# A change to a kernel

A Trainium2 kernel in Tile for eight cores. Each change is traced through the code before it is run; then its result is given, and at the end why.

## The inputs

From the reference program:

~~~python
kernel_name = 'mk_adj_ffn_d2_adj_r2_a02c66'
~~~

The reference program's inputs, by name, type and shape, before any split over the cores:

~~~text
x: bfloat16 [128, 64, 128]
adj: bfloat16 [128, 64, 64]
L0_gnn_W: bfloat16 [128, 128]
L0_gnn_a: bfloat16 [256, 1]
L0_ffn_Wr: bfloat16 [128, 8]
L0_ffn_W1s: bfloat16 [128, 512]
L0_ffn_b1s: bfloat16 [512]
L0_ffn_W2s: bfloat16 [512, 128]
L0_ffn_b2s: bfloat16 [128]
L0_ffn_W1p: bfloat16 [8, 128, 512]
L0_ffn_b1p: bfloat16 [8, 512]
L0_ffn_W2p: bfloat16 [8, 512, 128]
L0_ffn_b2p: bfloat16 [8, 128]
L1_gnn_W_t: bfloat16 [128, 128]
L1_gnn_b_t: bfloat16 [128]
L1_gnn_W_h: bfloat16 [128, 128]
L1_gnn_theta: bfloat16 [128, 128]
L1_ffn_Wg: bfloat16 [128, 8]
L1_ffn_bg: bfloat16 [8]
L1_ffn_W1: bfloat16 [8, 128, 256]
L1_ffn_b1: bfloat16 [8, 256]
L1_ffn_W2: bfloat16 [8, 256, 128]
L1_ffn_b2: bfloat16 [8, 128]
~~~

## The kernel

This version passes the check below.

~~~python
from contextlib import ExitStack
from concourse import mybir
from concourse.masks import make_identity
BF = mybir.dt.bfloat16
F32 = mybir.dt.float32
ACT = mybir.ActivationFunctionType
ALU = mybir.AluOpType
AX = mybir.AxisListType
ENG = mybir.EngineType
D = 128
GR = [(0, 2), (2, 4), (6, 2)]
TIE = 2.0 ** -20
def input_shard_spec():
    ax = ("core_a", "core_b", "hbm")
    return {"x": (ax, None, None), "adj": (ax, None, None)}
class Weaver:
    def __init__(self):
        self.flags = {}
        self.now = 0.0
    def set(self, flag, lat=0.0):
        self.flags[flag] = self.now + lat
    def run(self, streams):
        st = [[t, i, g, None] for i, (t, g) in enumerate(streams)]
        while st:
            ready = []
            for s in st:
                if s[3] is None:
                    ready.append((s[0], s[1], s))
                elif s[3] in self.flags:
                    ready.append((max(s[0], self.flags[s[3]]), s[1], s))
            assert ready, [s[3] for s in st]
            t, _, s = min(ready, key=lambda r: r[:2])
            self.now = max(self.now, t)
            s[3] = None
            try:
                y = next(s[2])
            except StopIteration:
                st.remove(s)
                continue
            if isinstance(y, str):
                s[0], s[3] = t, y
            else:
                s[0] = t + y
def kernel(tc, ins, outs):
    nc = tc.nc
    out = outs[0]
    with ExitStack() as es:
        cp = es.enter_context(tc.sbuf_pool(name="const", bufs=1))
        hp = es.enter_context(tc.sbuf_pool(name="hid", bufs=3))
        tp = es.enter_context(tc.sbuf_pool(name="tmp", bufs=3))
        pu = es.enter_context(tc.psum_pool(name="pu", bufs=2))
        pd = es.enter_context(tc.psum_pool(name="pd", bufs=2))
        pm = es.enter_context(tc.psum_pool(name="pm", bufs=2))
        es.enter_context(tc.manual_schedule(engines={ENG.PE, ENG.Activation, ENG.DVE, ENG.Pool, ENG.SP}))
        def cst(shape, dt, name):
            return cp.tile(shape, dt, name=name)
        def pmt(shape, dt):
            return pm.tile(shape, dt, name="mm")
        x_v = ins["x"].rearrange("(k b) t d -> (b t) k d", b=2)
        adj_v = ins["adj"].rearrange("(k b) i j -> (b i) k j", b=2)
        adj_b = ins["adj"].rearrange("(k b) i j -> b i k j", b=2)
        x_sb = cst([128, 8, D], BF, "x")
        adj_sb = cst([128, 8, 64], BF, "adj")
        A_bd = cst([128, 8, 128], BF, "Abd")
        W_sb = cst([128, D], BF, "W0")
        a_sb = cst([128, 2], BF, "a0")
        Wr_sb = cst([128, 8], BF, "Wr")
        b1raw = cst([52, 128], BF, "b1raw")
        b2cat = cst([9, D], BF, "b2cat")
        W1 = cst([128, 9, 512], BF, "W1")
        W2 = cst([128, 9, 4, D], BF, "W2")
        G3 = cst([128, 3, D], BF, "G3")
        bt = cst([1, D], BF, "bt")
        Wg_sb = cst([128, 8], BF, "Wg")
        bg = cst([1, 8], BF, "bg")
        b2r = cst([8, D], BF, "b2r")
        V1 = cst([128, 8, 256], BF, "V1")
        V2 = cst([128, 8, 2, D], BF, "V2")
        def ldx(eng, g):
            k0, n = GR[g]
            eng.dma_start(x_sb[:, k0:k0 + n, :], x_v[:, k0:k0 + n, :])
        def lda(eng, g):
            k0, n = GR[g]
            eng.dma_start(adj_sb[:, k0:k0 + n, :], adj_v[:, k0:k0 + n, :])
        ldx(nc.sync, 0)
        nc.scalar.dma_start(W_sb[:], ins["L0_gnn_W"][:, :])
        lda(nc.sync, 0)
        nc.scalar.dma_start(a_sb[:], ins["L0_gnn_a"].rearrange("(c f) o -> f (c o)", c=2))
        ldx(nc.sync, 1)
        nc.sync.dma_start(adj_sb[:, 2:8, :], adj_v[:, 2:8, :])
        nc.sync.dma_start(Wr_sb[:], ins["L0_ffn_Wr"][:, :])
        nc.sync.dma_start(b1raw[0:32, :], ins["L0_ffn_b1p"].rearrange("e (c f) -> (e c) f", c=4))
        nc.sync.dma_start(b1raw[32:36, :], ins["L0_ffn_b1s"].rearrange("(c f) -> c f", c=4))
        nc.sync.dma_start(b1raw[36:52, :], ins["L1_ffn_b1"].rearrange("e (c f) -> (e c) f", c=2))
        def lde(e):
            w1 = ins["L0_ffn_W1s"][:, :] if e == 8 else ins["L0_ffn_W1p"][e, :, :]
            w2 = ins["L0_ffn_W2s"] if e == 8 else ins["L0_ffn_W2p"][e, :, :]
            nc.sync.dma_start(W1[:, e, :], w1)
            nc.sync.dma_start(W2[:, e, :, :], w2.rearrange("(c f) d -> f c d", c=4))
        lde(0)
        lde(1)
        ldx(nc.sync, 2)
        for e in range(2, 9):
            lde(e)
        nc.sync.dma_start(b2cat[0:8, :], ins["L0_ffn_b2p"][:, :])
        nc.sync.dma_start(b2cat[8:9, :], ins["L0_ffn_b2s"].rearrange("(o d) -> o d", o=1))
        for i, nm in enumerate(["theta", "W_t", "W_h"]):
            nc.sync.dma_start(G3[:, i, :], ins["L1_gnn_" + nm][:, :])
        nc.sync.dma_start(bt[:], ins["L1_gnn_b_t"].rearrange("(o d) -> o d", o=1))
        nc.sync.dma_start(Wg_sb[:], ins["L1_ffn_Wg"][:, :])
        nc.sync.dma_start(bg[:], ins["L1_ffn_bg"].rearrange("(o d) -> o d", o=1))
        nc.sync.dma_start(b2r[:], ins["L1_ffn_b2"][:, :])
        nc.scalar.preload_act_table_set("natural_log_exp_and_others")
        ident = cst([128, 128], BF, "ident")
        make_identity(nc, ident[:])
        eps6 = cst([128, 1], F32, "eps6")
        nc.vector.memset(eps6[:], 1e-6)
        eps5 = cst([128, 1], F32, "eps5")
        nc.vector.memset(eps5[:], 1e-5)
        ones1 = cst([1, 128], BF, "ones1")
        nc.vector.memset(ones1[:], 1.0)
        onec = cst([128, 1], BF, "onec")
        nc.vector.memset(onec[:], 1.0)
        P_bd = cst([128, 8, 128], BF, "Pbd")
        nc.vector.memset(P_bd[:], 0.0)
        mhalf = cst([128, 8], F32, "mhalf")
        nc.gpsimd.memset(mhalf[:], -0.5)
        tie = cst([128, 8], F32, "tie")
        nc.gpsimd.iota(tie[:], pattern=[[1, 8]], base=0, channel_multiplier=0, allow_small_or_imprecise_dtypes=True)
        nc.gpsimd.tensor_scalar(tie[:], tie[:], -TIE, None, op0=ALU.mult)
        mT = [cst([9, 8, 128], BF, f"mT{i}") for i in range(2)]
        W = Weaver()
        b1T = cst([128, 52], F32, "b1T")
        wa = cst([128, 2, 64], BF, "wa")
        nWh = cst([128, D], BF, "nWh")
        bgt = cst([128, 8], F32, "bgt")
        AT = cst([128, 8, 128], BF, "AT")
        ladj = cst([128, 8, 64], F32, "ladj")
        xn = {}
        xT = {}
        for i in "abcd":
            xn[i] = cst([128, 8, D], BF, f"xn{i}")
            xT[i] = cst([128, 8, 128], BF, f"xT{i}")
        stt = cst([128, 4, 8, 6], F32, "stats")
        mvt = cst([128, 4, 8, 2], F32, "mv")
        rst = cst([128, 4, 8], F32, "rstd")
        x1 = cst([128, 8, D], F32, "x1")
        x2 = cst([128, 8, D], F32, "x2")
        x2m = cst([128, 8, D], F32, "x2m")
        x3 = cst([128, 8, D], F32, "x3")
        x4 = cst([128, 8, D], F32, "x4")
        yo = cst([128, 8, D], BF, "yo")
        def prep_wa():
            WT_ps = pmt([128, 128], BF)
            nc.tensor.transpose(WT_ps[:], W_sb[:], ident[:])
            WT = cst([128, 128], BF, "WT")
            nc.vector.tensor_copy(WT[:], WT_ps[:])
            wa_ps = pmt([128, 2], F32)
            nc.tensor.matmul(wa_ps[:], lhsT=WT[:], rhs=a_sb[:], start=True, stop=True)
            nc.vector.tensor_copy(wa[:], wa_ps[:].unsqueeze(2).to_broadcast([128, 2, 64]))
        def prep_b1():
            b1T_ps = pmt([128, 52], BF)
            nc.tensor.transpose(b1T_ps[:], b1raw[:], ident[0:52, 0:52])
            nc.vector.tensor_copy(b1T[:], b1T_ps[:])
        def layernorm(g, src, l, fast=False):
            k0, n = GR[g]
            s = slice(k0, k0 + n)
            li = "abcd".index(l)
            for k in range(k0, k0 + n):
                nc.vector.bn_stats(stt[:, li, k, :], src[:, k, :])
                yield 0.2
            for k in range(k0, k0 + n):
                nc.vector.bn_aggr(mvt[:, li, k, :], stt[:, li, k, :])
            rs = rst[:, li, s]
            if fast:
                yield 0.2 + 0.08 * n
                nc.scalar.activation(rs, mvt[:, li, s, 1], ACT.Ln, bias=eps5[:])
                nc.scalar.activation(rs, rs, ACT.Exp, scale=-0.5)
                yield 0.6
            else:
                nc.vector.tensor_scalar(rs, mvt[:, li, s, 1], 1e-5, None, op0=ALU.add)
                nc.gpsimd.tensor_tensor(rs, rs, mhalf[:, 0:n], op=ALU.pow)
                yield 0.7 + 0.25 * n
            for k in range(k0, k0 + n):
                eng = nc.vector if (g == 0 and fast and k % 2 == 0) else nc.gpsimd
                eng.tensor_scalar(xn[l][:, k, :], src[:, k, :], mvt[:, li, k, 0:1], rst[:, li, k:k + 1],
                                  op0=ALU.subtract, op1=ALU.mult)
            yield 0.4 if (g == 0 and fast) else 0.3 + 0.24 * n
            ps = pmt([128, n, 128], BF)
            for k in range(n):
                nc.tensor.transpose(ps[:, k, :], xn[l][:, k0 + k, :], ident[:])
            nc.vector.tensor_copy(xT[l][:, s, :], ps[:])
            yield 0.45 + 0.14 * n
        e_t = cst([128, 8, 64], F32, "e")
        mx = cst([128, 8], F32, "mx")
        sm = cst([128, 8], F32, "sm")
        wh = cst([128, 8, D], BF, "wh")
        pt = cst([128, 8, 128], BF, "pt")
        def bc(v, n, m):
            return v.unsqueeze(2).to_broadcast([128, n, m])
        def gnn0(g):
            k0, n = GR[g]
            s = slice(k0, k0 + n)
            if g == 0:
                prep_wa()
            yield from layernorm(g, x_sb, "a", fast=g < 2)
            if g < 2:
                sl = s if g == 0 else slice(k0, 8)
                nc.scalar.activation(ladj[:, sl, :], adj_sb[:, sl, :], ACT.Ln, bias=eps6[:], scale=1.0)
            xt = xT["a"]
            z = pmt([128, n, 64], F32)
            nc.tensor.matmul(z[0:64, :, :], lhsT=wa[:, 1, :], rhs=xt[:, s, 0:64], start=True, stop=False, skip_group_check=True)
            nc.tensor.matmul(z[64:128, :, :], lhsT=wa[:, 1, :], rhs=xt[:, s, 64:128], start=True, stop=False, skip_group_check=True)
            for k in range(n):
                nc.tensor.matmul(z[:, k, :], lhsT=xt[:, k0 + k, :], rhs=wa[:, 0, :], start=False, stop=(k == n - 1), skip_group_check=True)
            wh_ps = pmt([128, n, D], F32)
            for k in range(n):
                nc.tensor.matmul(wh_ps[:, k, :], lhsT=xt[:, k0 + k, :], rhs=W_sb[:], start=True, stop=True)
            e = e_t[:, s, :]
            nc.vector.tensor_scalar(e, z[:], 0.2, None, op0=ALU.mult)
            nc.vector.tensor_tensor(e, e, z[:], op=ALU.max)
            nc.vector.tensor_tensor(e, e, ladj[:, s, :], op=ALU.add)
            nc.vector.tensor_reduce(mx[:, s], e, axis=AX.X, op=ALU.max)
            nc.vector.tensor_tensor(e, e, bc(mx[:, s], n, 64), op=ALU.subtract)
            if g == 0:
                nc.scalar.copy(wh[:, s, :], wh_ps[:])
            else:
                nc.vector.tensor_copy(wh[:, s, :], wh_ps[:])
            yield 0.5 + 0.4 * n
            if g == 0:
                for b in range(2):
                    q = slice(64 * b, 64 * b + 64)
                    nc.scalar.activation(P_bd[q, s, q], e_t[q, s, :], ACT.Exp)
                yield 0.7
            else:
                nc.scalar.activation(e, e, ACT.Tanh, scale=-0.5)
                yield 0.5
                nc.gpsimd.tensor_scalar(e, e, 1.0, None, op0=ALU.add)
                yield 0.6
                nc.vector.reciprocal(e, e)
                yield 0.5
                for b in range(2):
                    q = slice(64 * b, 64 * b + 64)
                    nc.gpsimd.tensor_scalar(P_bd[q, s, q], e_t[q, s, :], 2.0, -1.0, op0=ALU.mult, op1=ALU.add)
                yield 0.6
            pt_ps = pmt([128, n, 128], BF)
            for k in range(n):
                nc.tensor.transpose(pt_ps[:, k, :], P_bd[:, k0 + k, :], ident[:])
            nc.vector.tensor_copy(pt[:, s, :], pt_ps[:])
            yield 0.45 + 0.14 * n
            s_ps = pmt([128, n], F32)
            for k in range(n):
                nc.tensor.matmul(s_ps[:, k:k + 1], lhsT=pt[:, k0 + k, :], rhs=onec[:], start=True, stop=True)
            o_ps = pmt([128, n, D], F32)
            for k in range(n):
                nc.tensor.matmul(o_ps[:, k, :], lhsT=pt[:, k0 + k, :], rhs=wh[:, k0 + k, :], start=True, stop=True)
            nc.vector.reciprocal(sm[:, s], s_ps[:])
            for k in range(n):
                nc.vector.scalar_tensor_tensor(x1[:, k0 + k, :], o_ps[:, k, :], sm[:, k0 + k:k0 + k + 1], x_sb[:, k0 + k, :], op0=ALU.mult, op1=ALU.add)
            yield 0.4 + 0.2 * n
            if g == 0:
                prep_b1()
            yield from layernorm(g, x1, "b", fast=g == 0)
            W.set(f"l0{g}")
            yield from router(g, 0, xT["b"], Wr_sb, tie)
        def adjnorm():
            yield "l00"
            nc.gpsimd.memset(A_bd[0:64, :, 64:128], 0.0)
            nc.gpsimd.memset(A_bd[64:128, :, 0:64], 0.0)
            for b in range(2):
                q = slice(b * 64, b * 64 + 64)
                nc.sync.dma_start(A_bd[q, :, q], adj_b[b])
            nc.gpsimd.memset(mT[0][:], 1.0)
            nc.sync.dma_start(V1[:], ins["L1_ffn_W1"].rearrange("e d f -> d e f"))
            nc.sync.dma_start(V2[:], ins["L1_ffn_W2"].rearrange("e (c f) d -> f e c d", c=2))
            yield "l01"
            yield 2.0
            nrm = cst([128, 8], F32, "nrm")
            nc.vector.tensor_reduce(nrm[:], A_bd[:], axis=AX.X, op=ALU.add)
            nc.vector.tensor_scalar(nrm[:], nrm[:], 1e-6, None, op0=ALU.add)
            nc.gpsimd.tensor_tensor(nrm[:], nrm[:], mhalf[:], op=ALU.pow)
            nc.gpsimd.tensor_tensor(A_bd[:], A_bd[:], bc(nrm[:], 8, 128), op=ALU.mult)
            nc.gpsimd.tensor_scalar(nWh[:], G3[:, 2, :], -1.0, None, op0=ALU.mult)
            yield 7.0
            for h in range(2):
                ps = pmt([128, 4, 128], BF)
                for k in range(4):
                    nc.tensor.transpose(ps[:, k, :], A_bd[:, h * 4 + k, :], ident[:])
                nc.vector.tensor_tensor(AT[:, h * 4:h * 4 + 4, :], ps[:], bc(nrm[:, h * 4:h * 4 + 4], 4, 128), op=ALU.mult)
                yield 1.0
            bg_ps = pmt([128, 8], F32)
            nc.tensor.matmul(bg_ps[:], lhsT=ones1[:], rhs=bg[:], start=True, stop=True)
            nc.vector.tensor_tensor(bgt[:], bg_ps[:], tie[:], op=ALU.add)
        lg = [cst([128, 8, 8], F32, f"lg{i}") for i in range(2)]
        m8 = [cst([128, 8, 8], F32, f"m8{i}") for i in range(2)]
        mk = [cst([128, 8, 8], F32, f"mk{i}") for i in range(2)]
        mkb = [cst([128, 8, 8], BF, f"mkb{i}") for i in range(2)]
        cc_t = cst([128, 8], F32, "cc")
        dd_t = cst([128, 8, 8], F32, "dd")
        def router(g, i, xt, Wsb, bias):
            k0, n = GR[g]
            s = slice(k0, k0 + n)
            ps = pmt([128, n, 8], F32)
            for k in range(n):
                nc.tensor.matmul(ps[:, k, :], lhsT=xt[:, k0 + k, :], rhs=Wsb[:], start=True, stop=True)
            l = lg[i][:, s, :]
            nc.vector.tensor_tensor(l, ps[:], bias[:].unsqueeze(1).to_broadcast([128, n, 8]), op=ALU.add)
            yield 0.3
            for k in range(k0, k0 + n):
                nc.vector.max(m8[i][:, k, :], lg[i][:, k, :])
            m = mk[i][:, s, :]
            m2 = m8[i][:, s, 1:2].to_broadcast([128, n, 8])
            nc.vector.tensor_tensor(m, l, m2, op=ALU.is_ge)
            yield 0.2
            if i == 0:
                nc.vector.tensor_tensor(cc_t[:, s], m8[i][:, s, 0], m8[i][:, s, 1], op=ALU.add)
                d = dd_t[:, s, :]
                nc.vector.scalar_tensor_tensor(d, bc(cc_t[:, s], n, 8), -0.5, l, op0=ALU.mult, op1=ALU.add)
                yield 0.3
                nc.scalar.activation(d, d, ACT.Tanh)
                yield 0.3
                nc.vector.tensor_scalar(d, d, 0.5, 0.5, op0=ALU.mult, op1=ALU.add)
                nc.vector.tensor_tensor(m, m, d, op=ALU.mult)
            W.set(f"mk{i}{g}")
            nc.gpsimd.tensor_copy(mkb[i][:, s, :], m)
            yield 0.8
            t_ps = pmt([8, n, 128], BF)
            for k in range(n):
                nc.tensor.transpose(t_ps[:, k, :], mkb[i][:, k0 + k, :], ident[:])
            nc.vector.tensor_copy(mT[i][0:8, s, :], t_ps[:])
            yield 0.4 + 0.14 * n
            W.set(f"mT{i}{g}")
        hts = {0: cst([128, 3, 4, 768], BF, "h0"), 1: cst([128, 3, 2, 768], BF, "h1")}
        def combine(layer, g, e, dn):
            k0, n = GR[g]
            s = slice(k0, k0 + n)
            if layer == 0 and e == 8:
                nc.vector.tensor_tensor(x2[:, s, :], dn[:], x2[:, s, :], op=ALU.add)
                W.set(f"x2{g}", 0.8)
                return
            if layer == 1 and e == 7:
                for k in range(n):
                    kk = k0 + k
                    nc.vector.scalar_tensor_tensor(yo[:, kk, :], dn[:, k, :], mk[1][:, kk, e:e + 1], x4[:, kk, :], op0=ALU.mult, op1=ALU.add)
                W.set(f"yo{g}", 0.8)
                return
            tmp = tp.tile([128, n, D], F32, name="tmp")
            nc.vector.tensor_tensor(tmp[:], dn[:], bc(mk[layer][:, s, e], n, D), op=ALU.mult)
            acc = x4 if layer else x2
            src = x1 if layer == 0 and e == 0 else acc
            nc.gpsimd.tensor_tensor(acc[:, s, :], src[:, s, :], tmp[:], op=ALU.add)
        def downs(layer, gs, e, h, hi):
            nch = 2 if layer else 4
            w2 = V2[:, e, :, :] if layer else W2[:, e, :, :]
            k0 = GR[gs[0]][0]
            for g in gs:
                g0, gn = GR[g]
                dn = pd.tile([128, gn, D], F32, name="dn")
                ex = layer == 0 and e == 8
                for k in range(gn):
                    t = slice((g0 - k0 + k) * 128, (g0 - k0 + k + 1) * 128)
                    for c in range(nch):
                        nc.tensor.matmul(dn[:, k, :], lhsT=h[:, hi, c, t], rhs=w2[:, c, :], start=(c == 0), stop=(c == nch - 1 and not ex))
                        last = k == gn - 1 and c == nch - 1
                        if c == nch - 1 and ex:
                            nc.tensor.matmul(dn[:, k, :], lhsT=mT[0][:, g0 + k, :], rhs=b2cat[:], start=False, stop=True)
                        if last:
                            combine(layer, g, e, dn)
                        yield
            return
        def main(steps):
            pend = None
            pn = 0
            cnt = [0, 0]
            for layer, gs, e, waits in steps:
                for f in waits:
                    if f not in W.flags and pend is not None:
                        for _ in pend:
                            pass
                        pend = None
                    yield f
                nch = 2 if layer else 4
                w1 = V1[:, e, :] if layer else W1[:, e, :]
                b0 = 36 + 2 * e if layer else 4 * e
                k0 = GR[gs[0]][0]
                n = sum(GR[g][1] for g in gs)
                T = n * 128
                h = hts[layer]
                hi = cnt[layer] % 3
                cnt[layer] += 1
                xf = xT["d" if layer else "b"][:, k0:k0 + n, :].rearrange("p k t -> p (k t)")
                for c in range(nch):
                    up = pu.tile([128, 1024], F32, name="up")
                    for t0 in range(0, T, 512):
                        t1 = min(T, t0 + 512)
                        nc.tensor.matmul(up[:, t0:t1], lhsT=w1[:, c * 128:(c + 1) * 128], rhs=xf[:, t0:t1], start=True, stop=True)
                    nc.scalar.activation(h[:, hi, c, 0:T], up[:, 0:T], ACT.Gelu, bias=b1T[:, b0 + c:b0 + c + 1], scale=1.0)
                    if pend is not None:
                        q = -(-pn // (nch - c)) if c < nch - 1 else pn
                        for _ in range(q):
                            next(pend, None)
                        pn -= q
                    yield 0.144 + T * 0.000833
                if pend is not None:
                    for _ in pend:
                        pass
                pend = downs(layer, gs, e, h, hi)
                pn = n * nch
                yield f"mk{layer}{gs[-1]}"
            for _ in pend:
                pass
        f_t = cst([128, 8, D], BF, "f")
        th_t = cst([128, 8, D], F32, "th")
        o_t = cst([128, 8, D], F32, "o")
        mn_t = cst([128, 8, D], F32, "mn")
        pre_t = cst([128, 8, D], F32, "pre")
        def gnn1(g):
            k0, n = GR[g]
            s = slice(k0, k0 + n)
            yield f"x2{g}"
            yield from layernorm(g, x2, "c")
            nc.gpsimd.tensor_scalar(x2m[:, s, :], x2[:, s, :], -2.0, None, op0=ALU.add)
            xt = xT["c"]
            f_ps = pmt([128, n, D], F32)
            for k in range(n):
                nc.tensor.matmul(f_ps[:, k, :], lhsT=xt[:, k0 + k, :], rhs=G3[:, 0, :], start=True, stop=True)
            nc.vector.tensor_copy(f_t[:, s, :], f_ps[:])
            yield 0.2
            t_ps = pmt([128, n, D], F32)
            for k in range(n):
                nc.tensor.matmul(t_ps[:, k, :], lhsT=xt[:, k0 + k, :], rhs=G3[:, 1, :], start=True, stop=False)
                nc.tensor.matmul(t_ps[:, k, :], lhsT=ones1[:], rhs=bt[:], start=False, stop=True)
            th = th_t[:, s, :]
            nc.scalar.activation(th, t_ps[:], ACT.Tanh, scale=0.5)
            yield 0.5 + 0.2 * n
            d_ps = pmt([128, n, D], F32)
            for k in range(n):
                nc.tensor.matmul(d_ps[:, k, :], lhsT=AT[:, k0 + k, :], rhs=f_t[:, k0 + k, :], start=True, stop=False)
                nc.tensor.matmul(d_ps[:, k, :], lhsT=xt[:, k0 + k, :], rhs=nWh[:], start=False, stop=True)
            th = th_t[:, s, :]
            nc.vector.scalar_tensor_tensor(th, th, 1.0, d_ps[:], op0=ALU.add, op1=ALU.mult)
            yield 0.3
            h_ps = pmt([128, n, D], F32)
            for k in range(n):
                nc.tensor.matmul(h_ps[:, k, :], lhsT=xt[:, k0 + k, :], rhs=G3[:, 2, :], start=True, stop=True)
            o = o_t[:, s, :]
            mn = mn_t[:, s, :]
            nc.vector.scalar_tensor_tensor(o, th, 0.5, h_ps[:], op0=ALU.mult, op1=ALU.add)
            yield 0.1
            nc.vector.tensor_scalar(mn, o, 0.0, 0.5, op0=ALU.min, op1=ALU.mult)
            yield 0.3 + 0.35 * n
            nc.scalar.activation(mn, mn, ACT.Tanh, scale=-1.0)
            nc.vector.scalar_tensor_tensor(pre_t[:, s, :], o, 0.0, x2m[:, s, :], op0=ALU.max, op1=ALU.add)
            yield 0.3 + 0.12 * n
            nc.vector.tensor_scalar(mn, mn, 1.0, None, op0=ALU.add)
            nc.vector.reciprocal(mn, mn)
            yield 0.1
            nc.vector.scalar_tensor_tensor(x3[:, s, :], mn, 2.0, pre_t[:, s, :], op0=ALU.mult, op1=ALU.add)
            yield 0.3
            yield from layernorm(g, x3, "d")
            W.set(f"l1{g}")
            yield from router(g, 1, xT["d"], Wg_sb, bgt)
            y_ps = pmt([128, n, D], F32)
            for k in range(n):
                nc.tensor.matmul(y_ps[:, k, :], lhsT=mT[1][0:8, k0 + k, :], rhs=b2r[:], start=True, stop=True)
            nc.vector.tensor_tensor(x4[:, s, :], y_ps[:], x3[:, s, :], op=ALU.add)
        out_v = out.rearrange("(r k b) t d -> (b t) r k d", r=8, b=2)
        def exchange(i, k0, n):
            every = cst([128, 8, n, D], BF, f"every{i}")
            ev = every[:].rearrange("p r k d -> p r (k d)")
            with tc.collective(replica_groups=[list(range(8))], shared_outs=[ev], sems=1) as cc:
                (recv,) = cc.sems
                inc = cc.remote_dma_broadcast_einops(ev, yo[:, k0:k0 + n, :].rearrange("p k d -> p (k d)"), remote_sem=recv, repeat="R p f -> S p R f")
                cc.wait_inc(recv, inc, acquire=[ev])
            for r in range(8):
                nc.sync.dma_start(out_v[:, r, k0:k0 + n, :], every[:, r, :, :])
        def ex01():
            yield "yo1"
            exchange(0, 0, 6)
        def ex2():
            yield "yo2"
            exchange(1, 6, 2)
        def mainstream():
            yield "l00"
            steps = [(0, [0], e, []) for e in range(4)]
            steps += [(0, [1], e, ["l01"] if e == 0 else []) for e in range(4)]
            steps += [(0, [0, 1], e, []) for e in range(4, 8)]
            steps += [(0, [0, 1], 8, ["mT00", "mT01"])]
            steps += [(0, [2], e, ["l02"] if e == 0 else ["mT02"] if e == 8 else []) for e in range(9)]
            steps += [(1, [0, 1], e, ["l10", "l11"] if e == 0 else []) for e in range(8)]
            steps += [(1, [2], e, ["l12"] if e == 0 else []) for e in range(8)]
            yield from main(steps)
        W.run([
            (0.0, gnn0(0)), (0.0, mainstream()), (0.5, gnn0(1)), (0.0, adjnorm()), (9.0, gnn0(2)),
            (0.0, gnn1(0)), (0.0, gnn1(1)), (0.0, gnn1(2)), (0.0, ex01()), (0.0, ex2()),
        ])
~~~

## The check

Each version is built for the chip and then run in the instruction-level simulator with its race detector on. The run must end, and the outputs must be finite and agree with the reference within bounds. A version can fail by a data race, a semaphore race, a deadlock, NaN or inf, wrong values, a read of memory that it has not written, or a refusal by the build. The simulator fills memory that was never written with NaN and refuses most reads of bytes that still belong to an earlier tile. Tile gives a tile its slot at its first write; tiles of one tag take their slots in the order in which the code first writes them, while other ready work may be reordered; a deadlock over slots is found when the kernel is built.

## Change 1, to the kernel above

~~~diff
--- before.py
+++ after.py
@@ -73,7 +73,7 @@
         bt = cst([1, D], BF, "bt")
         Wg_sb = cst([128, 8], BF, "Wg")
         bg = cst([1, 8], BF, "bg")
-        b2r = cst([8, D], BF, "b2r")
+        b2r = cst([9, D], BF, "b2r")
         V1 = cst([128, 8, 256], BF, "V1")
         V2 = cst([128, 8, 2, D], BF, "V2")
         def ldx(eng, g):
@@ -109,8 +109,9 @@
         nc.sync.dma_start(bt[:], ins["L1_gnn_b_t"].rearrange("(o d) -> o d", o=1))
         nc.sync.dma_start(Wg_sb[:], ins["L1_ffn_Wg"][:, :])
         nc.sync.dma_start(bg[:], ins["L1_ffn_bg"].rearrange("(o d) -> o d", o=1))
-        nc.sync.dma_start(b2r[:], ins["L1_ffn_b2"][:, :])
+        nc.sync.dma_start(b2r[0:8, :], ins["L1_ffn_b2"][:, :])
         nc.scalar.preload_act_table_set("natural_log_exp_and_others")
+        nc.gpsimd.memset(b2r[:], -1.0)
         ident = cst([128, 128], BF, "ident")
         make_identity(nc, ident[:])
         eps6 = cst([128, 1], F32, "eps6")
@@ -144,6 +145,7 @@
         stt = cst([128, 4, 8, 6], F32, "stats")
         mvt = cst([128, 4, 8, 2], F32, "mv")
         rst = cst([128, 4, 8], F32, "rstd")
+        nb = cst([128, 4, 8], F32, "nb")
         x1 = cst([128, 8, D], F32, "x1")
         x2 = cst([128, 8, D], F32, "x2")
         x2m = cst([128, 8, D], F32, "x2m")
@@ -162,35 +164,51 @@
             b1T_ps = pmt([128, 52], BF)
             nc.tensor.transpose(b1T_ps[:], b1raw[:], ident[0:52, 0:52])
             nc.vector.tensor_copy(b1T[:], b1T_ps[:])
-        def layernorm(g, src, l, fast=False):
-            k0, n = GR[g]
+        def layernorm(gs, src, l, fast=False, xeng=None):
+            k0 = GR[gs[0]][0]
+            n = sum(GR[g][1] for g in gs)
             s = slice(k0, k0 + n)
             li = "abcd".index(l)
+            xeng = xeng or "vvp"
             for k in range(k0, k0 + n):
                 nc.vector.bn_stats(stt[:, li, k, :], src[:, k, :])
                 yield 0.2
             for k in range(k0, k0 + n):
                 nc.vector.bn_aggr(mvt[:, li, k, :], stt[:, li, k, :])
+            yield 0.2 + 0.075 * n
             rs = rst[:, li, s]
             if fast:
-                yield 0.2 + 0.08 * n
                 nc.scalar.activation(rs, mvt[:, li, s, 1], ACT.Ln, bias=eps5[:])
                 nc.scalar.activation(rs, rs, ACT.Exp, scale=-0.5)
-                yield 0.6
+                yield 0.55
             else:
                 nc.vector.tensor_scalar(rs, mvt[:, li, s, 1], 1e-5, None, op0=ALU.add)
                 nc.gpsimd.tensor_tensor(rs, rs, mhalf[:, 0:n], op=ALU.pow)
-                yield 0.7 + 0.25 * n
+                yield 0.6 + 0.16 * n
+            if "a" in xeng:
+                nc.vector.scalar_tensor_tensor(nb[:, li, s], mvt[:, li, s, 0], -1.0, rs, op0=ALU.mult, op1=ALU.mult)
+                yield 0.2
+            cost = dict(v=0, p=0, a=0)
             for k in range(k0, k0 + n):
-                eng = nc.vector if (g == 0 and fast and k % 2 == 0) else nc.gpsimd
-                eng.tensor_scalar(xn[l][:, k, :], src[:, k, :], mvt[:, li, k, 0:1], rst[:, li, k:k + 1],
-                                  op0=ALU.subtract, op1=ALU.mult)
-            yield 0.4 if (g == 0 and fast) else 0.3 + 0.24 * n
-            ps = pmt([128, n, 128], BF)
-            for k in range(n):
-                nc.tensor.transpose(ps[:, k, :], xn[l][:, k0 + k, :], ident[:])
-            nc.vector.tensor_copy(xT[l][:, s, :], ps[:])
-            yield 0.45 + 0.14 * n
+                w = xeng[(k - k0) % len(xeng)]
+                cost[w] += dict(v=0.24, p=0.76, a=0.26)[w]
+                if w == "a":
+                    nc.scalar.activation(xn[l][:, k, :], src[:, k, :], ACT.Identity, scale=rst[:, li, k:k + 1], bias=nb[:, li, k:k + 1])
+                else:
+                    eng = nc.vector if w == "v" else nc.gpsimd
+                    eng.tensor_scalar(xn[l][:, k, :], src[:, k, :], mvt[:, li, k, 0:1], rst[:, li, k:k + 1],
+                                      op0=ALU.subtract, op1=ALU.mult)
+                if w == "v":
+                    yield 0.1
+            yield 0.2 + max(max(cost.values()) - 0.1 * n, 0)
+            for g in gs:
+                g0, gn = GR[g]
+                ps = pmt([128, gn, 128], BF)
+                for k in range(gn):
+                    nc.tensor.transpose(ps[:, k, :], xn[l][:, g0 + k, :], ident[:])
+                nc.vector.tensor_copy(xT[l][:, g0:g0 + gn, :], ps[:])
+                yield 0.05
+            yield 0.4 + 0.1 * n
         e_t = cst([128, 8, 64], F32, "e")
         mx = cst([128, 8], F32, "mx")
         sm = cst([128, 8], F32, "sm")
@@ -203,7 +221,7 @@
             s = slice(k0, k0 + n)
             if g == 0:
                 prep_wa()
-            yield from layernorm(g, x_sb, "a", fast=g < 2)
+            yield from layernorm([g], x_sb, "a", fast=g < 2, xeng=["v", "a", "vp"][g])
             if g < 2:
                 sl = s if g == 0 else slice(k0, 8)
                 nc.scalar.activation(ladj[:, sl, :], adj_sb[:, sl, :], ACT.Ln, bias=eps6[:], scale=1.0)
@@ -227,11 +245,11 @@
             else:
                 nc.vector.tensor_copy(wh[:, s, :], wh_ps[:])
             yield 0.5 + 0.4 * n
-            if g == 0:
+            if g < 2:
                 for b in range(2):
                     q = slice(64 * b, 64 * b + 64)
                     nc.scalar.activation(P_bd[q, s, q], e_t[q, s, :], ACT.Exp)
-                yield 0.7
+                yield 0.4 + 0.1 * n
             else:
                 nc.scalar.activation(e, e, ACT.Tanh, scale=-0.5)
                 yield 0.5
@@ -260,9 +278,9 @@
             yield 0.4 + 0.2 * n
             if g == 0:
                 prep_b1()
-            yield from layernorm(g, x1, "b", fast=g == 0)
+            yield from layernorm([g], x1, "b", fast=g == 0, xeng="v" if g == 0 else "vp")
             W.set(f"l0{g}")
-            yield from router(g, 0, xT["b"], Wr_sb, tie)
+            yield from router([g], 0, xT["b"], Wr_sb, tie)
         def adjnorm():
             yield "l00"
             nc.gpsimd.memset(A_bd[0:64, :, 64:128], 0.0)
@@ -270,7 +288,8 @@
             for b in range(2):
                 q = slice(b * 64, b * 64 + 64)
                 nc.sync.dma_start(A_bd[q, :, q], adj_b[b])
-            nc.gpsimd.memset(mT[0][:], 1.0)
+            for i in range(2):
+                nc.gpsimd.memset(mT[i][:], 1.0)
             nc.sync.dma_start(V1[:], ins["L1_ffn_W1"].rearrange("e d f -> d e f"))
             nc.sync.dma_start(V2[:], ins["L1_ffn_W2"].rearrange("e (c f) d -> f e c d", c=2))
             yield "l01"
@@ -297,8 +316,9 @@
         mkb = [cst([128, 8, 8], BF, f"mkb{i}") for i in range(2)]
         cc_t = cst([128, 8], F32, "cc")
         dd_t = cst([128, 8, 8], F32, "dd")
-        def router(g, i, xt, Wsb, bias):
-            k0, n = GR[g]
+        def router(gs, i, xt, Wsb, bias):
+            k0 = GR[gs[0]][0]
+            n = sum(GR[g][1] for g in gs)
             s = slice(k0, k0 + n)
             ps = pmt([128, n, 8], F32)
             for k in range(n):
@@ -321,7 +341,8 @@
                 yield 0.3
                 nc.vector.tensor_scalar(d, d, 0.5, 0.5, op0=ALU.mult, op1=ALU.add)
                 nc.vector.tensor_tensor(m, m, d, op=ALU.mult)
-            W.set(f"mk{i}{g}")
+            for g in gs:
+                W.set(f"mk{i}{g}")
             nc.gpsimd.tensor_copy(mkb[i][:, s, :], m)
             yield 0.8
             t_ps = pmt([8, n, 128], BF)
@@ -329,7 +350,8 @@
                 nc.tensor.transpose(t_ps[:, k, :], mkb[i][:, k0 + k, :], ident[:])
             nc.vector.tensor_copy(mT[i][0:8, s, :], t_ps[:])
             yield 0.4 + 0.14 * n
-            W.set(f"mT{i}{g}")
+            for g in gs:
+                W.set(f"mT{i}{g}")
         hts = {0: cst([128, 3, 4, 768], BF, "h0"), 1: cst([128, 3, 2, 768], BF, "h1")}
         def combine(layer, g, e, dn):
             k0, n = GR[g]
@@ -343,6 +365,11 @@
                     kk = k0 + k
                     nc.vector.scalar_tensor_tensor(yo[:, kk, :], dn[:, k, :], mk[1][:, kk, e:e + 1], x4[:, kk, :], op0=ALU.mult, op1=ALU.add)
                 W.set(f"yo{g}", 0.8)
+                return
+            if layer and g == 0 and e % 2:
+                for k in range(n):
+                    kk = k0 + k
+                    nc.vector.scalar_tensor_tensor(x4[:, kk, :], dn[:, k, :], mk[1][:, kk, e:e + 1], x4[:, kk, :], op0=ALU.mult, op1=ALU.add)
                 return
             tmp = tp.tile([128, n, D], F32, name="tmp")
             nc.vector.tensor_tensor(tmp[:], dn[:], bc(mk[layer][:, s, e], n, D), op=ALU.mult)
@@ -412,58 +439,62 @@
         f_t = cst([128, 8, D], BF, "f")
         th_t = cst([128, 8, D], F32, "th")
         o_t = cst([128, 8, D], F32, "o")
-        mn_t = cst([128, 8, D], F32, "mn")
+        ex_t = cst([128, 8, D], F32, "ex")
         pre_t = cst([128, 8, D], F32, "pre")
-        def gnn1(g):
-            k0, n = GR[g]
-            s = slice(k0, k0 + n)
-            yield f"x2{g}"
-            yield from layernorm(g, x2, "c")
-            nc.gpsimd.tensor_scalar(x2m[:, s, :], x2[:, s, :], -2.0, None, op0=ALU.add)
+        def gnn1(gs):
+            k0 = GR[gs[0]][0]
+            n = sum(GR[g][1] for g in gs)
+            rng = [(g, GR[g][0], GR[g][1], slice(GR[g][0], GR[g][0] + GR[g][1])) for g in gs]
+            for g in gs:
+                yield f"x2{g}"
+            yield from layernorm(gs, x2, "c")
             xt = xT["c"]
-            f_ps = pmt([128, n, D], F32)
-            for k in range(n):
-                nc.tensor.matmul(f_ps[:, k, :], lhsT=xt[:, k0 + k, :], rhs=G3[:, 0, :], start=True, stop=True)
-            nc.vector.tensor_copy(f_t[:, s, :], f_ps[:])
+            for g, g0, gn, s in rng:
+                f_ps = pmt([128, gn, D], F32)
+                for k in range(gn):
+                    nc.tensor.matmul(f_ps[:, k, :], lhsT=xt[:, g0 + k, :], rhs=G3[:, 0, :], start=True, stop=True)
+                nc.vector.tensor_copy(f_t[:, s, :], f_ps[:])
+                yield 0.3 + 0.06 * gn
+            for g, g0, gn, s in rng:
+                t_ps = pmt([128, gn, D], F32)
+                for k in range(gn):
+                    nc.tensor.matmul(t_ps[:, k, :], lhsT=xt[:, g0 + k, :], rhs=G3[:, 1, :], start=True, stop=False)
+                    nc.tensor.matmul(t_ps[:, k, :], lhsT=ones1[:], rhs=bt[:], start=False, stop=True)
+                nc.scalar.activation(th_t[:, s, :], t_ps[:], ACT.Tanh, scale=0.5)
+                yield 0.3 + 0.12 * gn
+            for g, g0, gn, s in rng:
+                d_ps = pmt([128, gn, D], F32)
+                for k in range(gn):
+                    nc.tensor.matmul(d_ps[:, k, :], lhsT=AT[:, g0 + k, :], rhs=f_t[:, g0 + k, :], start=True, stop=False)
+                    nc.tensor.matmul(d_ps[:, k, :], lhsT=xt[:, g0 + k, :], rhs=nWh[:], start=False, stop=True)
+                th = th_t[:, s, :]
+                nc.vector.scalar_tensor_tensor(th, th, 1.0, d_ps[:], op0=ALU.add, op1=ALU.mult)
+                yield 0.3 + 0.12 * gn
+            for g, g0, gn, s in rng:
+                h_ps = pmt([128, gn, D], F32)
+                for k in range(gn):
+                    nc.tensor.matmul(h_ps[:, k, :], lhsT=xt[:, g0 + k, :], rhs=G3[:, 2, :], start=True, stop=True)
+                nc.vector.scalar_tensor_tensor(o_t[:, s, :], th_t[:, s, :], 0.5, h_ps[:], op0=ALU.mult, op1=ALU.add)
+                yield 0.3 + 0.12 * gn
+            sa = slice(k0, k0 + n)
+            yield 0.3
+            nc.scalar.activation(ex_t[:, sa, :], o_t[:, sa, :], ACT.Exp)
+            for g, g0, gn, s in rng:
+                nc.vector.scalar_tensor_tensor(pre_t[:, s, :], o_t[:, s, :], 0.0, x2[:, s, :], op0=ALU.max, op1=ALU.add)
+            yield 2.0 + 0.12 * n
+            for g, g0, gn, s in rng:
+                nc.vector.scalar_tensor_tensor(x3[:, s, :], ex_t[:, s, :], 1.0, pre_t[:, s, :], op0=ALU.min, op1=ALU.add)
+                yield 0.13 * gn
             yield 0.2
-            t_ps = pmt([128, n, D], F32)
-            for k in range(n):
-                nc.tensor.matmul(t_ps[:, k, :], lhsT=xt[:, k0 + k, :], rhs=G3[:, 1, :], start=True, stop=False)
-                nc.tensor.matmul(t_ps[:, k, :], lhsT=ones1[:], rhs=bt[:], start=False, stop=True)
-            th = th_t[:, s, :]
-            nc.scalar.activation(th, t_ps[:], ACT.Tanh, scale=0.5)
-            yield 0.5 + 0.2 * n
-            d_ps = pmt([128, n, D], F32)
-            for k in range(n):
-                nc.tensor.matmul(d_ps[:, k, :], lhsT=AT[:, k0 + k, :], rhs=f_t[:, k0 + k, :], start=True, stop=False)
-                nc.tensor.matmul(d_ps[:, k, :], lhsT=xt[:, k0 + k, :], rhs=nWh[:], start=False, stop=True)
-            th = th_t[:, s, :]
-            nc.vector.scalar_tensor_tensor(th, th, 1.0, d_ps[:], op0=ALU.add, op1=ALU.mult)
-            yield 0.3
-            h_ps = pmt([128, n, D], F32)
-            for k in range(n):
-                nc.tensor.matmul(h_ps[:, k, :], lhsT=xt[:, k0 + k, :], rhs=G3[:, 2, :], start=True, stop=True)
-            o = o_t[:, s, :]
-            mn = mn_t[:, s, :]
-            nc.vector.scalar_tensor_tensor(o, th, 0.5, h_ps[:], op0=ALU.mult, op1=ALU.add)
-            yield 0.1
-            nc.vector.tensor_scalar(mn, o, 0.0, 0.5, op0=ALU.min, op1=ALU.mult)
-            yield 0.3 + 0.35 * n
-            nc.scalar.activation(mn, mn, ACT.Tanh, scale=-1.0)
-            nc.vector.scalar_tensor_tensor(pre_t[:, s, :], o, 0.0, x2m[:, s, :], op0=ALU.max, op1=ALU.add)
-            yield 0.3 + 0.12 * n
-            nc.vector.tensor_scalar(mn, mn, 1.0, None, op0=ALU.add)
-            nc.vector.reciprocal(mn, mn)
-            yield 0.1
-            nc.vector.scalar_tensor_tensor(x3[:, s, :], mn, 2.0, pre_t[:, s, :], op0=ALU.mult, op1=ALU.add)
-            yield 0.3
-            yield from layernorm(g, x3, "d")
-            W.set(f"l1{g}")
-            yield from router(g, 1, xT["d"], Wg_sb, bgt)
-            y_ps = pmt([128, n, D], F32)
-            for k in range(n):
-                nc.tensor.matmul(y_ps[:, k, :], lhsT=mT[1][0:8, k0 + k, :], rhs=b2r[:], start=True, stop=True)
-            nc.vector.tensor_tensor(x4[:, s, :], y_ps[:], x3[:, s, :], op=ALU.add)
+            yield from layernorm(gs, x3, "d")
+            for g in gs:
+                W.set(f"l1{g}")
+            yield from router(gs, 1, xT["d"], Wg_sb, bgt)
+            for g, g0, gn, s in rng:
+                y_ps = pmt([128, gn, D], F32)
+                for k in range(gn):
+                    nc.tensor.matmul(y_ps[:, k, :], lhsT=mT[1][:, g0 + k, :], rhs=b2r[:], start=True, stop=True)
+                nc.vector.tensor_tensor(x4[:, s, :], y_ps[:], x3[:, s, :], op=ALU.add)
         out_v = out.rearrange("(r k b) t d -> (b t) r k d", r=8, b=2)
         def exchange(i, k0, n):
             every = cst([128, 8, n, D], BF, f"every{i}")
@@ -491,6 +522,6 @@
             steps += [(1, [2], e, ["l12"] if e == 0 else []) for e in range(8)]
             yield from main(steps)
         W.run([
-            (0.0, gnn0(0)), (0.0, mainstream()), (0.5, gnn0(1)), (0.0, adjnorm()), (9.0, gnn0(2)),
-            (0.0, gnn1(0)), (0.0, gnn1(1)), (0.0, gnn1(2)), (0.0, ex01()), (0.0, ex2()),
+            (0.0, gnn0(0)), (0.0, mainstream()), (0.5, gnn0(1)), (0.0, adjnorm()), (7.0, gnn0(2)),
+            (0.0, gnn1([0, 1])), (0.0, gnn1([2])), (0.0, ex01()), (0.0, ex2()),
         ])
~~~

### Trace

1. The hunks in order.
   - `b2r` grows to `[9, D]`. The load goes to rows 0:8, and a later `nc.gpsimd.memset(b2r[:], -1.0)` covers rows 0:9.
   - New `nb` `[128,4,8]` F32. `layernorm` takes `gs` and `xeng`, with a ScalarE Identity path and per-group `pmt` transposes.
   - `gnn0`: new `xeng` arguments; group 1 uses Exp into `P_bd`.
   - `adjnorm`: both `mT` tiles get a memset.
   - `router` takes `gs`; `ps` is `[128,n,8]` and `t_ps` is `[8,n,128]`, with n up to 6.
   - `combine`: odd experts of layer 1, group 0, below expert 7, update `x4` in place on VectorE.
   - `gnn1` takes `gs`; groups 0 and 1 are fused; ELU is now Exp and min; the -1 comes through row 8 of `b2r`.
   - `W.run`: `gnn0(2)` starts at 7.0, and there are two `gnn1` streams.

2. `b2r`. The code writes `nc.sync.dma_start(b2r[0:8, :], ins["L1_ffn_b2"][:, :])` and only afterwards `nc.gpsimd.memset(b2r[:], -1.0)`. Does the bias survive? The accesses overlap on rows 0:8, so the memset is ordered behind the load and is the last writer. All nine rows end as -1.0. The later `y_ps` matmul contracts nine rows: two ones from the top-2 mask and row 8 of ones give -3, where b2[e1]+b2[e2]-1 is meant. This is a wrong-values fault on every schedule. It cannot hang: the sync loads ahead of it wait on no Pool work, so Pool is only late with what follows.

3. `layernorm`. `nb[:, li, s]` is written on VectorE from `mvt` and `rs` before ScalarE reads it as a bias. (x-mean)*rstd equals x*rstd + nb, and nb is -mean*rstd. The Trainium skill (ScalarE: Activation LUTs) gives func(scale*in+bias) with per-partition operands, so the operands are legal. For `gs=[0,1]`, n is 6, `k0` is 0, and `mhalf[:, 0:6]` lies inside 8 columns. Transposes are per group: 4*128*2 = 1024 bytes, inside a bank. Closed.

4. `gnn0` group 1. Exp writes `P_bd[q, s, q]`, whose off-diagonal blocks were zeroed by `nc.vector.memset(P_bd[:], 0.0)`. `e` already has its maximum subtracted, and `s_ps` normalises. Closed.

5. PSUM. `pu` takes 2*4 KiB, four banks; `pd` two; `pm` two: eight in all. The largest `pmt` in `gnn1` is `[128,4,128]` F32, 2048 bytes. The router with n=6 takes 192 and 1536 bytes. Every `pmt` is consumed before the next yield, so no slot cycle appears.

6. `mT[1]`. Its memset is emitted on `l00`; router 1 writes rows 0:8 far later, and row 8 stays 1.0. The nine-row lhsT matches the nine-row `b2r`. Closed.

7. ELU: min(exp(o),1) + max(o,0) + x2 is ELU+1+x2, and the -1 is to come from row 8. `x3` feeds layer norm "d" while one too large everywhere. The mean removes a constant, so `xT["d"]` is unaffected. Closed apart from step 2.

8. `x4`: who writes it before `combine(1, ...)` reads it? The first value comes from `nc.vector.tensor_tensor(x4[:, s, :], y_ps[:], x3[:, s, :], op=ALU.add)` at the end of `gnn1`. `main` waits only on `l10`, `l11` and `mk11`, so emission order is decided by the Weaver's clock.

9. When does `main` reach layer 1? `l00` falls near 8.7. Four experts on group 0 cost 4*4*0.357 = 5.7; four on group 1 cost 9.1; five on both cost 5*4*0.784 = 15.7, to about 39.3. Group 2 costs 9*1.43 = 12.9, to about 52. `x21` is set near 40.4 with latency 0.8. `gnn1([0, 1])` then spends about 6.0 in layer norm "c", 8.9 in the body and 6.0 in layer norm "d", so `l10` and `l11` come near 62. `main` is therefore parked about 10 earlier and resumes exactly at that time, called L.

10. After L, `gnn1` yields 0.3, then 0.2, sets `mk10` and `mk11` at L+0.5, yields 0.8, then `yield 0.4 + 0.14 * n` with n=6, which is 1.24. Both `x4` writes are emitted at L+2.54.

11. After L, `main` emits expert 0: chunk 0 at L, chunk 1 at L+0.784, finished at L+1.568. `mk11` is already set, so expert 1 starts at L+1.568. There `pn` is 12, `nch` is 2, and q is 6. Group 0 needs 2*2 = 4 calls of `next`, so the fourth runs `combine(1, 0, 0, dn)`. Expert 0 is even, so the new in-place branch is skipped, and `nc.gpsimd.tensor_tensor(acc[:, s, :], src[:, s, :], tmp[:], op=ALU.add)` runs with `src` = `acc` = `x4`. Nothing has written `x4[:, 0:2, :]` yet.

12. Chunk 1 at L+2.352 drains the other six calls and runs `combine(1, 1, 0, dn)`, which reads `x4[:, 2:6, :]`, also before L+2.54. Did the old timing have this order? There group 1 had n=4, so its `x4` was emitted at L+0.5+0.8+0.96 = 2.26, ahead of 2.352, and group 0 ran in its own earlier stream. Fusing the groups moves the write past both reads. Dependencies follow program order, so Tile cannot repair it: the add reads never-written bytes, and the later `y` write then discards expert 0's contribution.

13. The odd-expert branch runs in order after `x4` exists: expert 1's combine comes at L+3.14. Group 2 alone: `l12` is long set when layer 1 of groups 0 and 1 ends, so its `x4` precedes its combines.

14. Weighing. Two faults hold on every schedule. The Pool add reads `x4` before any writer, in Tile or as NaN fill while running; that is met first. The overwritten `b2r` would surface only at the final comparison. The forecast is a read of memory never written, with wrong values or a NaN report as the alternatives, depending on where that read is caught.

Verdict before the run: it reads memory that it has not written, or goes out of bounds (chance of passing: 2 in 100).

### Result

The version read memory that it had not written, or went out of bounds.

~~~text
concourse.bass_interp.WorkerFailure: Worker process crashed during simulation: 1 (exit code 1), 2 (exit code 1), 3 (exit code 1), 4 (exit code 1), 5 (exit code 1), 6 (exit code 1), 7 (exit code 1), 8 (exit code 1)
Worker 1 raised RuntimeError: Attempt to read data for sbuf tensor x4_215 (id: 54) accessed memory that's uninitialized
(The other workers' errors are in this exception's `raised`, and on stderr.)
~~~

## Trying a fix

Steps 10 to 12 found it: the uninitialized `x4` is expert 0's accumulator, read before `gnn1` emits its first write. `main` must park its undrained `pend` on an `x4` flag. An expert 1 entry wait would drain it early. Step 2's late `b2r` memset is mended too.

~~~diff
--- before.py
+++ after.py
@@ -110,7 +110,7 @@
         nc.sync.dma_start(Wg_sb[:], ins["L1_ffn_Wg"][:, :])
         nc.sync.dma_start(bg[:], ins["L1_ffn_bg"].rearrange("(o d) -> o d", o=1))
+        nc.gpsimd.memset(b2r[:], -1.0)
         nc.sync.dma_start(b2r[0:8, :], ins["L1_ffn_b2"][:, :])
         nc.scalar.preload_act_table_set("natural_log_exp_and_others")
-        nc.gpsimd.memset(b2r[:], -1.0)
         ident = cst([128, 128], BF, "ident")
         make_identity(nc, ident[:])
@@ -434,5 +434,5 @@
                 pend = downs(layer, gs, e, h, hi)
                 pn = n * nch
-                yield f"mk{layer}{gs[-1]}"
+                yield f"x4{gs[-1]}" if layer else f"mk0{gs[-1]}"
             for _ in pend:
                 pass
@@ -496,4 +496,5 @@
                     nc.tensor.matmul(y_ps[:, k, :], lhsT=mT[1][:, g0 + k, :], rhs=b2r[:], start=True, stop=True)
                 nc.vector.tensor_tensor(x4[:, s, :], y_ps[:], x3[:, s, :], op=ALU.add)
+                W.set(f"x4{g}")
         out_v = out.rearrange("(r k b) t d -> (b t) r k d", r=8, b=2)
         def exchange(i, k0, n):
~~~

Layer 1 downs now start only after the `x4` write of the last group in `gs`, and the masks are set earlier in that stream. No Weaver cycle appears, because `gnn1` waits only on `x2` flags from layer 0. The parked `pend` holds no PSUM tile yet. Rows 0:8 of `b2r` keep the bias and row 8 keeps -1.0. The remaining risk is a numerical fault hidden by the stopped run, which the recount does not show. Chance of passing: 93 in 100.

The patched version passed the check.

The run passed: the outputs agree with the reference within bounds. Neither mend was tested alone, and the patched version was not run on a chip. The `x4` flag cures the fault by emitting the first write ahead of expert 0's add. On the Weaver's clock `main` now parks from L+1.568 to L+2.54 before expert 1. The flags could instead stand in expert 0's `waits`, which would park its up-projections too.

## Why change 1 failed

The deciding rule is in the code and the check: dependencies follow the order in which the code emits accesses, and the simulator refuses a read of unwritten SBUF. Before the change group 1's `x4` write led its read by about 0.09 on the Weaver's clock, and group 0 was written earlier by its own stream; no flag stood behind either. The same rule governs `b2r`: the last write emitted wins. By the code a chip would be harmed (not run): the later y write also discards expert 0's term.

The trace in hindsight. The forecast was right. Steps 10 to 12 decided it, setting the `x4` write at L+2.54 against reads at L+1.568 and L+2.352. Recounted, the clock holds: `l00` 8.69, layer norm 6.03, body 8.92, L near 62. The result settles step 14's doubt over where the read is caught: during simulation. Step 2's second fault, `b2r` left all -1.0, never came to a comparison in the failing run. The patched version does not have it: the memset now precedes the load of rows 0:8, and its outputs agreed with the reference.

To carry over. When generators that share an accumulator are fused or retimed under a cost-driven emitter, recount the emission time of its first writer against every reader, or make the readers' emission wait on a flag set after that write, since Tile's dependencies follow emission order.
